# A change to a kernel

A Trainium2 kernel in raw Bass. Each change is traced through the code before it is run; then its result is given, and at the end why.

## The inputs

From the reference program:

~~~python
kernel_name = 'mk_seq_preln_d1_jaxref_r2_7df2fe'
_drawn_inputs = setup_inputs
def setup_inputs(seed: int=0):
    np.random.seed(seed)
    _w = jnp.asarray
    def _L0_attn_setup():
        import jax, jax.numpy as jnp
        import numpy as np
        from jax import lax
        N_EMBD = 512
        N_HEAD = 16
        HEAD_DIM = N_EMBD // N_HEAD
        EPS = 1e-06
        B, T = (4, 1024)
        def _feature_map(x):
            return jax.nn.elu(x) + 1.0
        key = jax.random.key(seed)
        ks = jax.random.split(key, 5)
        scale = 1.0 / np.sqrt(N_EMBD)
        return {'x': jax.random.normal(ks[0], (B, T, N_EMBD), jnp.float32), 'W_attn': jax.random.normal(ks[1], (N_EMBD, 3 * N_EMBD), jnp.float32) * scale, 'b_attn': jax.random.normal(ks[2], (3 * N_EMBD,), jnp.float32) * 0.01, 'W_proj': jax.random.normal(ks[3], (N_EMBD, N_EMBD), jnp.float32) * scale, 'b_proj': jax.random.normal(ks[4], (N_EMBD,), jnp.float32) * 0.01}
    _L0_attn_in = _L0_attn_setup()
    def _L0_ffn_setup():
        import jax, jax.numpy as jnp
        import numpy as np
        FP8_MAX = 448.0
        SCALE = 1.0
        _FP8_DTYPE = getattr(jnp, 'float8_e4m3fn', jnp.float16)
        def quantize_e4m3(t, scale):
            return jnp.clip(t / scale, -FP8_MAX, FP8_MAX).astype(_FP8_DTYPE)
        key = jax.random.key(seed)
        kx, kw = jax.random.split(key)
        B, N, C, F = (8, 2048, 512, 512)
        x = jax.random.normal(kx, (B, N, C), dtype=jnp.float32)
        weight = jax.random.normal(kw, (F, C), dtype=jnp.float32) * 0.02
        bias = jnp.zeros((F,), dtype=jnp.float32)
        return {'x': x, 'weight': weight, 'bias': bias}
    _L0_ffn_in = _L0_ffn_setup()
    _d = {'L0_attn_x': _L0_attn_in['x'], 'L0_attn_W_attn': _L0_attn_in['W_attn'], 'L0_attn_b_attn': _L0_attn_in['b_attn'], 'L0_attn_W_proj': _L0_attn_in['W_proj'], 'L0_attn_b_proj': _L0_attn_in['b_proj'], 'L0_ffn_weight': _L0_ffn_in['weight'], 'L0_ffn_bias': _L0_ffn_in['bias']}
    _x0 = _d['L0_attn_x']
    _d['L0_attn_x'] = jax.random.normal(jax.random.fold_in(jax.random.key(seed), 1), (8, 1024, 512), dtype=_x0.dtype)
    del _x0
    return _d
def setup_inputs(seed=0):
    import zlib
    import numpy as np
    out = dict(_drawn_inputs(seed))
    spreads = {'L0_ffn_bias': (0.0, 0.1)}
    factors = {'L0_attn_b_attn': 4.521, 'L0_attn_b_proj': 4.684}
    for name, (base, spread) in spreads.items():
        noise = np.random.default_rng([zlib.crc32(name.encode()), seed]).standard_normal(out[name].shape)
        drawn = base * np.exp(spread * noise) if base else spread * noise
        out[name] = jnp.asarray(drawn.astype(out[name].dtype))
    for name, factor in factors.items():
        out[name] = (out[name] * factor).astype(out[name].dtype)
    return out
~~~

## The kernel

This version passes the check below.

~~~python
from contextlib import ExitStack
import concourse.bass as bass
from concourse import mybir
ALU = mybir.AluOpType
ACT = mybir.ActivationFunctionType
AX = mybir.AxisListType
F32 = mybir.dt.float32
F32R = mybir.dt.float32r
F16 = mybir.dt.float16
BF16 = mybir.dt.bfloat16
F8 = mybir.dt.float8e4
I32 = mybir.dt.int32
D = 512
B = 8
T = 1024
P = 128
NT = B * T // P
NB = NT // 4
PER = T // P
LN_EPS = 1e-5
DEN_EPS = 1e-6
NX = 16
NR = 3
class Queues:
    ENGINES = ("pe", "act", "dve", "pool", "sp")
    def __init__(self):
        self.ops = {e: [] for e in self.ENGINES}
        self.count = {e: 0 for e in self.ENGINES}
    def do(self, eng, fn, *waits, tick=True):
        self.ops[eng].append((waits, fn, tick and (eng, 1)))
        if tick:
            self.count[eng] += 1
            return eng, self.count[eng]
        return None
    def dma(self, eng, fn, name, value, *waits):
        self.ops[eng].append((waits, fn, (name, 16)))
        return name, value
    def run(self, eng, e, sems):
        seen = {}
        for waits, fn, tick in self.ops[eng]:
            for name, value in waits:
                if seen.get(name, 0) < value:
                    e.wait_ge(sems[name], value)
                    seen[name] = value
            ins = fn(e)
            if tick:
                ins.then_inc(sems[tick[0]], tick[1])
def build(nc, x_d, wa_d, ba_d, wp_d, bp_d, wf_d, bf_d, out_d):
    ctx = ExitStack()
    with ctx:
        def sb(name, shape, dt):
            return ctx.enter_context(nc.sbuf_tensor(name, shape, dt))
        def psum(name):
            return ctx.enter_context(nc.psum_tensor(name, [P, 512], F32))
        xs = sb("xs", [P, NX, D], F32)
        xn = sb("xn", [P, 4, D], F32)
        xth = sb("xth", [P, 4, D], F16)
        xtl = sb("xtl", [P, 4, D], F16)
        qkv = [sb(f"qkv{i}", [P, 12, D], F32) for i in range(2)]
        ktok = sb("ktok", [P, 2, D], F32)
        rel = sb("rel", [P, 2, D], F32)
        sm = sb("sm", [P, 4, D], F32)
        state = sb("state", [P, 2, D], F32)
        delta = sb("delta", [P, D], F32)
        cum = sb("cum", [P, 2, D], F32)
        carry = sb("carry", [P, 4], F32)
        qc = sb("qc", [P, 4, D], F32)
        dene = sb("dene", [P, D], F32)
        rden = sb("rden", [P, 2, D], F32)
        y = sb("y", [P, D], F32)
        yh = sb("yh", [P, 2, D], F32R)
        yl = sb("yl", [P, 2, D], F32R)
        x2 = sb("x2", [P, 2, D], F32)
        x2t = sb("x2t", [P, 2, D], F8)
        o16 = sb("o16", [P, 2, D], F16)
        wh = sb("wh", [P, 4, 3 * D], F16)
        wl = sb("wl", [P, 4, 3 * D], F16)
        wph = sb("wph", [P, 4, D], F32R)
        wpl = sb("wpl", [P, 4, D], F32R)
        wft = sb("wft", [P, 4, D], BF16)
        causal = sb("causal", [P, P], BF16)
        blk = sb("blk", [P, P], F32)
        ident = sb("ident", [P, P], F32)
        bqk = sb("bqk", [P, 8], F32)
        bv = sb("bv", [P, D], F32)
        bp = sb("bp", [P, D], F32)
        bf = sb("bf", [P, D], F32)
        half = sb("half", [P, 1], F32)
        st1 = sb("st1", [P, 4, 12], F32)
        st2 = sb("st2", [P, 4, 12], F32)
        wm = sb("wm", [P, 8], F32)
        R = [psum(f"R{i}") for i in range(NR)]
        S = [psum(f"S{i}") for i in range(4)]
        Y = psum("Y")
        q = Queues()
        do = q.do
        dma_sems = ["wa", "wp", "wf", "bias"] + [f"xi{i}" for i in range(NX)] + [f"xo{i}" for i in range(NX)]
        sems = {n: ctx.enter_context(nc.semaphore(f"s_{n}")) for n in [*Queues.ENGINES, *dma_sems]}
        tok = {}
        ring = {"n": 0, "free": [()] * NR}
        def take():
            r = ring["n"] % NR
            ring["n"] += 1
            return r, ring["free"][r]
        def give(r, *tokens):
            ring["free"][r] = tokens
        def group(r, frees, mms, *waits):
            last = None
            for i, (o, a, b, start, stop) in enumerate(mms):
                last = do("pe", lambda e, o=o, a=a, b=b, s=start, t=stop: e.matmul(
                    o, a, b, start=s, stop=t, skip_group_check=True),
                    *(waits if i == 0 else ()), *(frees if i == 0 else ()), tick=i == len(mms) - 1)
            return last
        def transposes(r, frees, ins, *waits):
            last = None
            for i, a in enumerate(ins):
                last = do("pe", lambda e, a=a, i=i: e.transpose(R[r][:, i * P:(i + 1) * P], a, ident[:, :]),
                          *(waits if i == 0 else ()), *(frees if i == 0 else ()), tick=i == len(ins) - 1)
            return last
        def four(t):
            return t.rearrange("p (g m) -> p g m", g=4)
        def over(t):
            return t.unsqueeze(1).broadcast_to([P, 4, P])
        def load_x(m):
            i = m % NX
            waits = (tok["store", m - NX],) if m >= NX else ()
            tok["load", m] = q.dma("sp", lambda e: e.dma_start(xs[:, i, :], x_d[m * P:(m + 1) * P, :]),
                                   f"xi{i}", 16 * (m // NX + 1), *waits)
        raw = qkv[1][:, :, :].rearrange("p a n -> p (a n)").rearrange("p (k n) -> p k n", k=4)
        for m in range(4):
            load_x(m)
        tok["wa"] = q.dma("act", lambda e: e.dma_start(raw, wa_d.rearrange("(k p) n -> p k n", p=P)), "wa", 16)
        q.dma("act", lambda e: e.dma_start(bqk[:, :], ba_d[0:2 * D].rearrange("(i p) -> p i", p=P), allow_slow_non_contiguous=True), "bias", 16)
        q.dma("act", lambda e: e.dma_start(bv[:, :], ba_d[2 * D:3 * D].partition_broadcast(P)), "bias", 32)
        q.dma("act", lambda e: e.dma_start(bp[:, :], bp_d.partition_broadcast(P)), "bias", 48)
        tok["bias"] = q.dma("act", lambda e: e.dma_start(bf[:, :], bf_d.partition_broadcast(P)), "bias", 64)
        tok["wp"] = q.dma("act", lambda e: e.dma_start(sm[:, :, :], wp_d.rearrange("(k p) n -> p k n", p=P)),
                          "wp", 16)
        tok["wf"] = q.dma("act", lambda e: e.dma_start(qc[:, :, :], wf_d.rearrange("(k p) n -> p k n", p=P)),
                          "wf", 16)
        for m in range(4, 12):
            load_x(m)
        z = do("pool", lambda e: e.memset(ident[:, :], 0.0))
        tok["ident"] = do("pool", lambda e: e.affine_select(
            out=ident[:, :], in_=ident[:, :], compare_op=ALU.not_equal, fill=1.0, base=0,
            pattern=[[-1, P]], channel_multiplier=1), z)
        z = do("pool", lambda e: e.memset(causal[:, :], 1.0))
        tok["causal"] = do("pool", lambda e: e.affine_select(
            out=causal[:, :], in_=causal[:, :], compare_op=ALU.is_ge, fill=0.0, base=0,
            pattern=[[1, P]], channel_multiplier=-1), z)
        z = do("pool", lambda e: e.memset(blk[:, :], 0.0))
        for h in range(4):
            z = do("pool", lambda e, h=h: e.memset(blk[32 * h:32 * h + 32, 32 * h:32 * h + 32], 1.0), z)
        tok["blk"] = z
        def norm(src, dst, st, key, n, ready, reuse):
            row = st[:, n % 4, :]
            free = (tok[key, n - 4],) if n >= 4 else ()
            a = do("dve", lambda e: e.bn_stats(row[:, 0:6], src), ready, *free)
            a = do("dve", lambda e: e.bn_aggr(row[:, 6:8], row[:, 0:6]), a)
            do("dve", lambda e: e.tensor_scalar(row[:, 8:9], row[:, 6:7], -1.0, None, ALU.mult), a, tick=False)
            a = do("dve", lambda e: e.tensor_scalar(row[:, 9:10], row[:, 7:8], LN_EPS, None, ALU.add))
            a = do("pool", lambda e: e.tensor_tensor(row[:, 10:11], row[:, 9:10], half[:, :], ALU.pow), a, tok["half"])
            tok[key, n] = do("pool", lambda e: e.tensor_scalar(
                dst, src, row[:, 8:9], row[:, 10:11], ALU.add, ALU.mult), a, *reuse)
        def ln1(m):
            i = m % NX
            norm(xs[:, i, :], xn[:, m % 4, :], st1, "xn", m, tok["load", m],
                 (tok["t1", m - 4],) if m >= 4 else ())
            tok["xb", m] = do("pool", lambda e: e.tensor_tensor(xs[:, i, :], xs[:, i, :], bp[:, :], ALU.add),
                              tok["xn", m], tok["bias"])
        def t1(m):
            j, t = divmod(m, 4)
            r, free = take()
            tok["t1", m] = transposes(r, free, [xn[:, t, k * P:(k + 1) * P] for k in range(4)],
                                      tok["xn", m], tok["ident"])
            cols = slice(t * P, (t + 1) * P)
            reuse = (tok["qkv", j - 1, 8 + t],) if j else ()
            a = do("act", lambda e: e.activation(xth[:, :, cols], four(R[r][:, :]), ACT.Copy), tok["t1", m],
                   *reuse)
            b = do("dve", lambda e: e.tensor_tensor(xtl[:, :, cols], four(R[r][:, :]), xth[:, :, cols],
                                                    ALU.subtract), a, *reuse)
            tok["xt", m] = b
            give(r, a, b)
        def proj_qkv(j, i):
            dst = qkv[j % 2]
            r, free = take()
            mms = []
            last_use = (tok["av", 4 * j - 5],) if j >= 2 else ()
            if i < 8:
                cols = slice(i * P, (i + 1) * P)
                for k in range(4):
                    for a, b in ((wh, xth), (wh, xtl), (wl, xth)):
                        mms.append((R[r][:, :], a[:, k, cols], b[:, k, :], not mms, len(mms) == 11))
                tok["qkv", j, i] = group(r, free, mms, *(tok["xt", 4 * j + t] for t in range(4)), tok["w"])
                reuse = last_use + ((tok["qc", j - 2, i % 4],) if j >= 2 else ())
                e1 = do("act", lambda e: e.activation(dst[:, i, :], R[r][:, :], ACT.Exp, scale=wm[:, 5:6],
                                                      bias=bqk[:, i:i + 1]),
                        tok["qkv", j, i], tok["wm"], tok["bias"], *reuse)
                u = tok.get("nrel", 0)
                tok["nrel"] = u + 1
                a = do("act", lambda e: e.activation(rel[:, u % 2, :], R[r][:, :], ACT.Relu, scale=wm[:, 5:6],
                                                     bias=bqk[:, i:i + 1]),
                       *((tok["phi_n", u - 2],) if u >= 2 else ()))
                give(r, a)
                tok["phi", j, i] = tok["phi_n", u] = do("dve", lambda e: e.scalar_tensor_tensor(
                    dst[:, i, :], dst[:, i, :], 1.0, rel[:, u % 2, :], ALU.min, ALU.add), a)
            else:
                t = i - 8
                cols = slice(t * P, (t + 1) * P)
                for k in range(4):
                    for a, b in ((xth, wh), (xth, wl), (xtl, wh)):
                        mms.append((R[r][:, :], a[:, k, cols], b[:, k, 2 * D:], not mms, len(mms) == 11))
                tok["qkv", j, i] = group(r, free, mms, tok["xt", 4 * j + t], tok["w"])
                tok["v", j, t] = do("dve", lambda e: e.scalar_tensor_tensor(
                    dst[:, i, :], R[r][:, :], wm[:, 5:6], bv[:, :], ALU.mult, ALU.add),
                    tok["qkv", j, i], tok["wm"], tok["bias"], *last_use)
                give(r, tok["v", j, t])
        def denominators(j, g):
            src = qkv[j % 2]
            u = 4 * j + g
            c = cum[:, g % 2, :]
            start = 0.0 if j % 2 == 0 else carry[:, g:g + 1]
            a = do("dve", lambda e: e.tensor_tensor_scan(c, src[:, 4 + g, :], src[:, 4 + g, :], start,
                                                         ALU.add, ALU.bypass),
                   tok["phi", j, 4 + g], *((tok["qc_n", u - 2],) if u >= 2 else ()),
                   *((tok["carry", j - 1, g],) if j % 2 else ()))
            if j % 2 == 0:
                tok["carry", j, g] = do("dve", lambda e: e.tensor_copy(carry[:, g:g + 1], c[:, D - 1:D]), a)
                a = tok["carry", j, g]
            tok["qc", j, g] = tok["qc_n", u] = do("pool", lambda e: e.tensor_tensor(
                qc[:, g, :], c, src[:, g, :], ALU.mult), a, tok["phi", j, g],
                *((tok["den", 4 * j - 1],) if j else (tok["wft"],)))
        def parts(n):
            j, c = divmod(n, 4)
            return qkv[j % 2], j, c, slice(c * P, (c + 1) * P)
        def k_tokens(n):
            src, j, c, cols = parts(n)
            if n % PER == PER - 1:
                return
            r, free = take()
            a = transposes(r, free, [src[:, 4 + g, cols] for g in range(4)],
                           *(tok["phi", j, 4 + g] for g in range(4)))
            tok["ktok", n] = do("act", lambda e: e.activation(ktok[:, n % 2, :], R[r][:, :], ACT.Copy), a,
                                *((tok["delta", n - 2],) if ("delta", n - 2) in tok else ()))
            give(r, tok["ktok", n])
        def scores(n):
            src, j, c, cols = parts(n)
            mm = {}
            for g in range(4):
                for h in range(4):
                    rows = slice(32 * h, 32 * h + 32)
                    free = (tok["s_read", n - 1, h],) if n and g == 0 else ()
                    mm[h] = do("pe", lambda e, g=g, h=h, rows=rows: e.matmul(
                        S[h][:, g * P:(g + 1) * P], src[rows, 4 + g, cols], src[rows, g, cols],
                        start=True, stop=True),
                        tok["phi", j, g], tok["phi", j, 4 + g], *free, tick=g == 3)
            for h in range(4):
                reuse = (tok["av", n - 1],) if n else (tok["wpl"],)
                if h < 2:
                    tok["s_read", n, h] = tok["sm", n, h] = do("dve", lambda e, h=h: e.tensor_tensor(
                        four(sm[:, h, :]), four(S[h][:, :]), over(causal[:, :]), ALU.mult),
                        mm[h], tok["causal"], *reuse)
                else:
                    a = do("act", lambda e, h=h: e.activation(sm[:, h, :], S[h][:, :], ACT.Copy), mm[h], *reuse)
                    tok["s_read", n, h] = a
                    tok["sm", n, h] = do("pool", lambda e, h=h: e.affine_select(
                        out=four(sm[:, h, :]), in_=four(sm[:, h, :]), compare_op=ALU.is_ge, fill=0.0, base=0,
                        pattern=[[0, 4], [1, P]], channel_multiplier=-1), a)
        def update(n):
            src, j, c, cols = parts(n)
            if n % PER == PER - 1:
                return
            r, free = take()
            mms = [(R[r][:, g * P:(g + 1) * P], ktok[:, n % 2, g * P:(g + 1) * P],
                    src[:, 8 + c, g * P:(g + 1) * P], True, True) for g in range(4)]
            tok["delta", n] = group(r, free, mms, tok["ktok", n], tok["v", j, c])
            new = state[:, (n + 1) % 2, :]
            reuse = (tok["av", n - 1],) if n else ()
            if n % PER == 0:
                a = do("dve", lambda e: e.tensor_tensor(four(new), four(R[r][:, :]), over(blk[:, :]), ALU.mult),
                       tok["delta", n], tok["blk"], *reuse)
                tok["state", n + 1] = a
            else:
                a = do("dve", lambda e: e.tensor_tensor(four(delta[:, :]), four(R[r][:, :]), over(blk[:, :]),
                                                        ALU.mult),
                       tok["delta", n], *((tok["added"],) if "added" in tok else ()))
                tok["state", n + 1] = tok["added"] = do("pool", lambda e: e.tensor_tensor(
                    new, state[:, n % 2, :], delta[:, :], ALU.add), a, tok["state", n], *reuse)
            give(r, a)
        def den(n):
            src, j, c, cols = parts(n)
            r, free = take()
            mms = [(R[r][:, g * P:(g + 1) * P], blk[:, :], qc[:, g, cols], True, True) for g in range(4)]
            tok["den", n] = group(r, free, mms, tok["blk"], *(tok["qc", j, g] for g in range(4)))
            a = do("act", lambda e: e.activation(dene[:, :], R[r][:, :], ACT.Copy, bias=DEN_EPS), tok["den", n],
                   *((tok["rden", n - 1],) if n else ()))
            give(r, a)
            tok["rden", n] = do("dve", lambda e: e.reciprocal(rden[:, n % 2, :], dene[:, :]), a,
                                *((tok["y", n - 2],) if n >= 2 else ()))
        def values(n):
            src, j, c, cols = parts(n)
            first = n % PER == 0
            free = (tok["y", n - 1],) if n else ()
            if not first:
                for g in range(4):
                    do("pe", lambda e, g=g: e.matmul(
                        Y[:, g * P:(g + 1) * P], state[:, n % 2, g * P:(g + 1) * P], src[:, g, cols],
                        start=g == 0, stop=False, skip_group_check=True), tok["state", n], *free, tick=False)
            for g in range(4):
                for h in range(4):
                    col = (4 * g + h) * 32
                    a = do("pe", lambda e, g=g, h=h, col=col: e.matmul(
                        Y[32 * h:32 * h + 32, g * P:(g + 1) * P], src[:, 8 + c, col:col + 32],
                        sm[:, h, g * P:(g + 1) * P], start=first and g == 0, stop=True, skip_group_check=True),
                        tok["sm", n, h], tok["v", j, c], *free, tick=g == 3 and h == 3)
            tok["av", n] = a
            reuse = (tok["yl", n - 1], tok["yh", n - 1]) if n else ()
            tok["y", n] = do("dve", lambda e: e.tensor_tensor(y[:, :], Y[:, :], rden[:, n % 2, :], ALU.mult),
                             a, tok["rden", n], *reuse)
            reuse = (tok["proj", n - 2],) if n >= 2 else ()
            tok["yh", n] = do("act", lambda e: e.activation(yh[:, n % 2, :], y[:, :], ACT.Copy), tok["y", n], *reuse)
            tok["yl", n] = do("pool", lambda e: e.tensor_tensor(
                yl[:, n % 2, :], y[:, :], yh[:, n % 2, :].bitcast(F32), ALU.subtract), tok["yh", n], *reuse)
        def proj(n):
            r, free = take()
            mms = []
            for g in range(4):
                for a, b in ((yh, wph), (yh, wpl), (yl, wph)):
                    mms.append((R[r][:, :], a[:, n % 2, g * P:(g + 1) * P], b[:, g, :], not mms, len(mms) == 11))
            tok["proj", n] = group(r, free, mms, tok["yl", n], tok["wpl"])
            x = xs[:, n % NX, :]
            a = do("dve", lambda e: e.tensor_tensor(x, R[r][:, :], x, ALU.add), tok["proj", n], tok["xb", n])
            give(r, a)
            norm(x, x2[:, n % 2, :], st2, "x2", n, a, (tok["t2", n - 2],) if n >= 2 else ())
            tok["x1b", n] = do("pool", lambda e: e.tensor_tensor(x, x, bf[:, :], ALU.add), tok["x2", n])
        def t2(n):
            r, free = take()
            tok["t2", n] = transposes(r, free, [x2[:, n % 2, k * P:(k + 1) * P] for k in range(4)], tok["x2", n])
            tok["x2t", n] = do("act", lambda e: e.activation(x2t[:, n % 2, :], R[r][:, :], ACT.Copy, saturate=False),
                               tok["t2", n], *((tok["ffn", n - 2],) if n >= 2 else ()))
            give(r, tok["x2t", n])
        def ffn(n):
            r, free = take()
            mms = [(R[r][:, :], x2t[:, n % 2, k * P:(k + 1) * P], wft[:, k, :], k == 0, k == 3) for k in range(4)]
            tok["ffn", n] = group(r, free, mms, tok["x2t", n], tok["wft"])
            a = do("act", lambda e: e.activation(o16[:, n % 2, :], R[r][:, :], ACT.Copy), tok["ffn", n],
                   *((tok["out", n - 2],) if n >= 2 else ()))
            give(r, a)
            x = xs[:, n % NX, :]
            tok["out", n] = do("dve", lambda e: e.tensor_tensor(x, o16[:, n % 2, :], x, ALU.add), a, tok["x1b", n])
            tok["store", n] = q.dma("sp", lambda e: e.dma_start(out_d[n * P:(n + 1) * P, :], x),
                                    f"xo{n % NX}", 16 * (n // NX + 1), tok["out", n])
        flat = qkv[1][:, :, :].rearrange("p a n -> p (a n)")
        do("dve", lambda e: e.tensor_reduce(wm[:, 0:1], flat, AX.X, ALU.max), tok["wa"], tick=False)
        a = do("dve", lambda e: e.tensor_reduce(wm[:, 1:2], flat, AX.X, ALU.min))
        a = do("pool", lambda e: e.partition_all_reduce(wm[:, 2:4], wm[:, 0:2], P, bass.bass_isa.ReduceOp.absmax), a,
               tok["blk"])
        tok["half"] = do("pool", lambda e: e.memset(half[:, :], -0.5), a)
        for m in range(4):
            ln1(m)
        a = do("dve", lambda e: e.tensor_tensor(wm[:, 4:5], wm[:, 2:3], wm[:, 3:4], ALU.max), a)
        a = do("dve", lambda e: e.tensor_scalar(wm[:, 4:5], wm[:, 4:5], 2.0 ** -80, 2.0 ** 100, ALU.max, ALU.min), a)
        a = do("dve", lambda e: e.tensor_scalar(wm[:, 4:5].bitcast(I32), wm[:, 4:5].bitcast(I32), 0x7F800000, None,
                                                ALU.bitwise_and), a)
        tok["wm"] = do("dve", lambda e: e.tensor_scalar(wm[:, 5:6], wm[:, 4:5], 2.0 ** -13, None, ALU.mult), a)
        a = do("dve", lambda e: e.reciprocal(wm[:, 6:7], wm[:, 5:6]), tok["wm"])
        a = do("dve", lambda e: e.tensor_scalar(wh[:, :, :], raw, wm[:, 6:7], None, ALU.mult), a)
        tok["w"] = do("dve", lambda e: e.scalar_tensor_tensor(wl[:, :, :], raw, wm[:, 6:7], wh[:, :, :],
                                                              ALU.mult, ALU.subtract), a)
        for m in range(4):
            t1(m)
        a = do("act", lambda e: e.activation(wph[:, :, :], sm[:, :, :], ACT.Copy), tok["wp"])
        tok["wpl"] = do("dve", lambda e: e.tensor_tensor(wpl[:, :, :], sm[:, :, :], wph[:, :, :].bitcast(F32),
                                                         ALU.subtract), a)
        def ffn_weight():
            w = qc[:, :, :]
            lo = xn[:, 0, :].bitcast(F8).rearrange("p (k n) -> p k n", k=4)
            hi = xn[:, 1, :].bitcast(F8).rearrange("p (k n) -> p k n", k=4)
            tmp = qkv[1][:, 0:4, :]
            big = qkv[1][:, 4:8, :]
            free = [tok["t1", m] for m in range(4)]
            do("dve", lambda e: e.tensor_scalar(lo, w, 240.0, -240.0, ALU.min, ALU.max, saturate=False),
               tok["wf"], *free, tick=False)
            a = do("dve", lambda e: e.tensor_scalar(tmp, w, 0.5, 224.0, ALU.mult, ALU.min), tok["w"])
            a = do("dve", lambda e: e.tensor_scalar(hi, tmp, -224.0, None, ALU.max, saturate=False), a)
            b = do("dve", lambda e: e.tensor_tensor(big, w, w, ALU.mult))
            b = do("dve", lambda e: e.tensor_scalar(big, big, 128.0 * 128.0, None, ALU.is_gt), b)
            a = do("dve", lambda e: e.scalar_tensor_tensor(tmp, hi, 2.0, lo, ALU.mult, ALU.subtract), a)
            a = do("dve", lambda e: e.tensor_tensor(tmp, tmp, big, ALU.mult), a, b)
            a = do("dve", lambda e: e.tensor_tensor(w, tmp, lo, ALU.add), a)
            for k in range(4):
                r, free = take()
                b = transposes(r, free, [w[:, f, k * P:(k + 1) * P] for f in range(4)], a, tok["ident"])
                tok["wft"] = do("act", lambda e, r=r, k=k: e.activation(wft[:, k, :], R[r][:, :], ACT.Copy), b)
                give(r, tok["wft"])
        for i in range(6):
            proj_qkv(0, i)
        ffn_weight()
        for i in range(6, 12):
            proj_qkv(0, i)
        for m in range(4, 8):
            ln1(m)
        for g in range(4):
            denominators(0, g)
        for n in range(NT + 3):
            j, c = divmod(n, 4)
            if n < NT:
                more = j + 1 < NB
                if n + 12 < NT:
                    load_x(n + 12)
                if c == 0 and more:
                    for t in range(4):
                        t1(4 * j + 4 + t)
                if n + 8 < NT:
                    ln1(n + 8)
                k_tokens(n)
                scores(n)
                if more:
                    proj_qkv(j + 1, 3 * c)
                update(n)
                den(n)
                if more:
                    proj_qkv(j + 1, 3 * c + 1)
                values(n)
                if more:
                    proj_qkv(j + 1, 3 * c + 2)
                if c == 3 and more:
                    for g in range(4):
                        denominators(j + 1, g)
            if 3 <= n:
                ffn(n - 3)
            if 2 <= n < NT + 2:
                t2(n - 2)
            if 1 <= n < NT + 1:
                proj(n - 1)
        q.ops["sp"].append(([tok["store", n] for n in range(NT - NX, NT)], None, None))
        block = ctx.enter_context(nc.Block())
        @block.sync
        def _(e):
            last = q.ops["sp"].pop()
            q.run("sp", e, sems)
            for name, value in last[0]:
                e.wait_ge(sems[name], value)
        @block.scalar
        def _(e):
            q.run("act", e, sems)
        @block.vector
        def _(e):
            q.run("dve", e, sems)
        @block.gpsimd
        def _(e):
            q.run("pool", e, sems)
        @block.tensor
        def _(e):
            q.run("pe", e, sems)
_INS = ["L0_attn_x", "L0_attn_W_attn", "L0_attn_b_attn", "L0_attn_W_proj", "L0_attn_b_proj", "L0_ffn_weight",
        "L0_ffn_bias"]
def kernel(**inputs):
    import numpy as np
    import concourse.bacc as bacc
    from concourse.bass_utils import run_bass_kernel_spmd
    nc = bacc.Bacc("TRN2", target_bir_lowering=False, num_devices=1)
    arrays, args = {}, []
    for name in _INS:
        a = np.ascontiguousarray(inputs[name])
        if name == "L0_attn_x":
            a = a.reshape(B * T, D)
        arrays[f"in_{name}"] = a
        args.append(nc.dram_tensor(f"in_{name}", a.shape, mybir.dt.from_np(a.dtype), kind="ExternalInput").ap())
    args.append(nc.dram_tensor("out_0", (B * T, D), F32, kind="ExternalOutput").ap())
    build(nc, *args)
    r = run_bass_kernel_spmd(nc, [arrays], core_ids=[0])
    return r.results[0]["out_0"].reshape(B, T, D)
~~~

## The check

Each version is built for the chip and then run in the instruction-level simulator with its race detector on. The run must end, and the outputs must be finite and agree with the reference within bounds. A version can fail by a data race, a semaphore race, a deadlock, NaN or inf, wrong values, a read of memory that it has not written, or a refusal by the build. The simulator fills memory that was never written with NaN and refuses most reads of bytes that still belong to an earlier tile.

## Change 1, to the kernel above

~~~diff
--- before.py
+++ after.py
@@ -5,7 +5,6 @@
 ACT = mybir.ActivationFunctionType
 AX = mybir.AxisListType
 F32 = mybir.dt.float32
-F32R = mybir.dt.float32r
 F16 = mybir.dt.float16
 BF16 = mybir.dt.bfloat16
 F8 = mybir.dt.float8e4
@@ -68,15 +67,15 @@
         dene = sb("dene", [P, D], F32)
         rden = sb("rden", [P, 2, D], F32)
         y = sb("y", [P, D], F32)
-        yh = sb("yh", [P, 2, D], F32R)
-        yl = sb("yl", [P, 2, D], F32R)
+        yh = sb("yh", [P, 2, D], F16)
+        yl = sb("yl", [P, 2, D], F16)
         x2 = sb("x2", [P, 2, D], F32)
         x2t = sb("x2t", [P, 2, D], F8)
         o16 = sb("o16", [P, 2, D], F16)
         wh = sb("wh", [P, 4, 3 * D], F16)
         wl = sb("wl", [P, 4, 3 * D], F16)
-        wph = sb("wph", [P, 4, D], F32R)
-        wpl = sb("wpl", [P, 4, D], F32R)
+        wph = sb("wph", [P, 4, D], F16)
+        wpl = sb("wpl", [P, 4, D], F16)
         wft = sb("wft", [P, 4, D], BF16)
         causal = sb("causal", [P, P], BF16)
         blk = sb("blk", [P, P], F32)
@@ -88,13 +87,15 @@
         half = sb("half", [P, 1], F32)
         st1 = sb("st1", [P, 4, 12], F32)
         st2 = sb("st2", [P, 4, 12], F32)
-        wm = sb("wm", [P, 8], F32)
+        wm = sb("wm", [P, 24], F32)
         R = [psum(f"R{i}") for i in range(NR)]
         S = [psum(f"S{i}") for i in range(4)]
         Y = psum("Y")
+        UP_W, UP_P = wm[:, 16:17], wm[:, 17:18]
+        UN_W, UN_V, UN_P = wm[:, 14:15], wm[:, 22:23], wm[:, 23:24]
         q = Queues()
         do = q.do
-        dma_sems = ["wa", "wp", "wf", "bias"] + [f"xi{i}" for i in range(NX)] + [f"xo{i}" for i in range(NX)]
+        dma_sems = ["wa0", "wa1", "wa2", "wa3", "wp", "wf", "bias"] + [f"xi{i}" for i in range(NX)] + [f"xo{i}" for i in range(NX)]
         sems = {n: ctx.enter_context(nc.semaphore(f"s_{n}")) for n in [*Queues.ENGINES, *dma_sems]}
         tok = {}
         ring = {"n": 0, "free": [()] * NR}
@@ -129,13 +130,15 @@
         raw = qkv[1][:, :, :].rearrange("p a n -> p (a n)").rearrange("p (k n) -> p k n", k=4)
         for m in range(4):
             load_x(m)
-        tok["wa"] = q.dma("act", lambda e: e.dma_start(raw, wa_d.rearrange("(k p) n -> p k n", p=P)), "wa", 16)
+        for k in range(4):
+            tok["wa", k] = q.dma("act", lambda e, k=k: e.dma_start(raw[:, k, :], wa_d[k * P:(k + 1) * P, :]),
+                                 f"wa{k}", 16)
+        tok["wp"] = q.dma("act", lambda e: e.dma_start(sm[:, :, :], wp_d.rearrange("(k p) n -> p k n", p=P)),
+                          "wp", 16)
         q.dma("act", lambda e: e.dma_start(bqk[:, :], ba_d[0:2 * D].rearrange("(i p) -> p i", p=P), allow_slow_non_contiguous=True), "bias", 16)
         q.dma("act", lambda e: e.dma_start(bv[:, :], ba_d[2 * D:3 * D].partition_broadcast(P)), "bias", 32)
         q.dma("act", lambda e: e.dma_start(bp[:, :], bp_d.partition_broadcast(P)), "bias", 48)
         tok["bias"] = q.dma("act", lambda e: e.dma_start(bf[:, :], bf_d.partition_broadcast(P)), "bias", 64)
-        tok["wp"] = q.dma("act", lambda e: e.dma_start(sm[:, :, :], wp_d.rearrange("(k p) n -> p k n", p=P)),
-                          "wp", 16)
         tok["wf"] = q.dma("act", lambda e: e.dma_start(qc[:, :, :], wf_d.rearrange("(k p) n -> p k n", p=P)),
                           "wf", 16)
         for m in range(4, 12):
@@ -152,6 +155,7 @@
         for h in range(4):
             z = do("pool", lambda e, h=h: e.memset(blk[32 * h:32 * h + 32, 32 * h:32 * h + 32], 1.0), z)
         tok["blk"] = z
+        tok["half"] = do("pool", lambda e: e.memset(half[:, :], -0.5), z)
         def norm(src, dst, st, key, n, ready, reuse):
             row = st[:, n % 4, :]
             free = (tok[key, n - 4],) if n >= 4 else ()
@@ -191,14 +195,14 @@
                 for k in range(4):
                     for a, b in ((wh, xth), (wh, xtl), (wl, xth)):
                         mms.append((R[r][:, :], a[:, k, cols], b[:, k, :], not mms, len(mms) == 11))
-                tok["qkv", j, i] = group(r, free, mms, *(tok["xt", 4 * j + t] for t in range(4)), tok["w"])
+                tok["qkv", j, i] = group(r, free, mms, *(tok["xt", 4 * j + t] for t in range(4)), tok["w", i // 4])
                 reuse = last_use + ((tok["qc", j - 2, i % 4],) if j >= 2 else ())
-                e1 = do("act", lambda e: e.activation(dst[:, i, :], R[r][:, :], ACT.Exp, scale=wm[:, 5:6],
+                e1 = do("act", lambda e: e.activation(dst[:, i, :], R[r][:, :], ACT.Exp, scale=UN_W,
                                                       bias=bqk[:, i:i + 1]),
-                        tok["qkv", j, i], tok["wm"], tok["bias"], *reuse)
+                        tok["qkv", j, i], tok["scales"], tok["bias"], *reuse)
                 u = tok.get("nrel", 0)
                 tok["nrel"] = u + 1
-                a = do("act", lambda e: e.activation(rel[:, u % 2, :], R[r][:, :], ACT.Relu, scale=wm[:, 5:6],
+                a = do("act", lambda e: e.activation(rel[:, u % 2, :], R[r][:, :], ACT.Relu, scale=UN_W,
                                                      bias=bqk[:, i:i + 1]),
                        *((tok["phi_n", u - 2],) if u >= 2 else ()))
                 give(r, a)
@@ -210,10 +214,10 @@
                 for k in range(4):
                     for a, b in ((xth, wh), (xth, wl), (xtl, wh)):
                         mms.append((R[r][:, :], a[:, k, cols], b[:, k, 2 * D:], not mms, len(mms) == 11))
-                tok["qkv", j, i] = group(r, free, mms, tok["xt", 4 * j + t], tok["w"])
+                tok["qkv", j, i] = group(r, free, mms, tok["xt", 4 * j + t], tok["w", 2])
                 tok["v", j, t] = do("dve", lambda e: e.scalar_tensor_tensor(
-                    dst[:, i, :], R[r][:, :], wm[:, 5:6], bv[:, :], ALU.mult, ALU.add),
-                    tok["qkv", j, i], tok["wm"], tok["bias"], *last_use)
+                    dst[:, i, :], R[r][:, :], UN_V, bv[:, :], ALU.mult, ALU.add),
+                    tok["qkv", j, i], tok["scales"], tok["bv"], *last_use)
                 give(r, tok["v", j, t])
         def denominators(j, g):
             src = qkv[j % 2]
@@ -320,7 +324,7 @@
             reuse = (tok["proj", n - 2],) if n >= 2 else ()
             tok["yh", n] = do("act", lambda e: e.activation(yh[:, n % 2, :], y[:, :], ACT.Copy), tok["y", n], *reuse)
             tok["yl", n] = do("pool", lambda e: e.tensor_tensor(
-                yl[:, n % 2, :], y[:, :], yh[:, n % 2, :].bitcast(F32), ALU.subtract), tok["yh", n], *reuse)
+                yl[:, n % 2, :], y[:, :], yh[:, n % 2, :], ALU.subtract), tok["yh", n], *reuse)
         def proj(n):
             r, free = take()
             mms = []
@@ -329,7 +333,8 @@
                     mms.append((R[r][:, :], a[:, n % 2, g * P:(g + 1) * P], b[:, g, :], not mms, len(mms) == 11))
             tok["proj", n] = group(r, free, mms, tok["yl", n], tok["wpl"])
             x = xs[:, n % NX, :]
-            a = do("dve", lambda e: e.tensor_tensor(x, R[r][:, :], x, ALU.add), tok["proj", n], tok["xb", n])
+            a = do("dve", lambda e: e.scalar_tensor_tensor(x, R[r][:, :], UN_P, x, ALU.mult, ALU.add),
+                   tok["proj", n], tok["xb", n])
             give(r, a)
             norm(x, x2[:, n % 2, :], st2, "x2", n, a, (tok["t2", n - 2],) if n >= 2 else ())
             tok["x1b", n] = do("pool", lambda e: e.tensor_tensor(x, x, bf[:, :], ALU.add), tok["x2", n])
@@ -350,28 +355,50 @@
             tok["out", n] = do("dve", lambda e: e.tensor_tensor(x, o16[:, n % 2, :], x, ALU.add), a, tok["x1b", n])
             tok["store", n] = q.dma("sp", lambda e: e.dma_start(out_d[n * P:(n + 1) * P, :], x),
                                     f"xo{n % NX}", 16 * (n // NX + 1), tok["out", n])
-        flat = qkv[1][:, :, :].rearrange("p a n -> p (a n)")
-        do("dve", lambda e: e.tensor_reduce(wm[:, 0:1], flat, AX.X, ALU.max), tok["wa"], tick=False)
-        a = do("dve", lambda e: e.tensor_reduce(wm[:, 1:2], flat, AX.X, ALU.min))
-        a = do("pool", lambda e: e.partition_all_reduce(wm[:, 2:4], wm[:, 0:2], P, bass.bass_isa.ReduceOp.absmax), a,
-               tok["blk"])
-        tok["half"] = do("pool", lambda e: e.memset(half[:, :], -0.5), a)
+        def pow2(dst, src, *waits):
+            return do("dve", lambda e: e.tensor_scalar(dst.bitcast(I32), src.bitcast(I32), 0x7F800000, None,
+                                                       ALU.bitwise_and), *waits)
+        def scales():
+            b = tok["wp"]
+            for k in range(4):
+                do("dve", lambda e, k=k: e.tensor_reduce(wm[:, k:k + 1], raw[:, k, :], AX.X, ALU.max,
+                                                         apply_absolute_value=True), tok["wa", k], tick=False)
+            do("dve", lambda e: e.tensor_reduce(wm[:, 4:5], bv[:, :], AX.X, ALU.max, apply_absolute_value=True),
+               tok["bias"], tick=False)
+            a = do("dve", lambda e: e.tensor_reduce(wm[:, 7:8], sm[:, :, :].rearrange("p k n -> p (k n)"), AX.X,
+                                                    ALU.max, apply_absolute_value=True), b)
+            a = do("dve", lambda e: e.tensor_reduce(wm[:, 6:7], wm[:, 0:4], AX.X, ALU.max), a)
+            a = do("pool", lambda e: e.partition_all_reduce(wm[:, 8:10], wm[:, 6:8], P,
+                                                            bass.bass_isa.ReduceOp.absmax), a, tok["blk"])
+            tok["reduced"] = a
+            a = do("dve", lambda e: e.tensor_scalar(wm[:, 10:12], wm[:, 8:10], 2.0 ** -80, 2.0 ** 80, ALU.max,
+                                                    ALU.min), a)
+            a = pow2(wm[:, 12:14], wm[:, 10:12], a)
+            a = do("dve", lambda e: e.tensor_scalar(wm[:, 14:16], wm[:, 12:14], 2.0 ** -13, None, ALU.mult), a)
+            tok["up"] = do("dve", lambda e: e.reciprocal(wm[:, 16:18], wm[:, 14:16]), a)
+            a = do("dve", lambda e: e.scalar_tensor_tensor(wm[:, 18:19], wm[:, 12:13], 2.0 * D, wm[:, 4:5],
+                                                           ALU.mult, ALU.add))
+            a = pow2(wm[:, 19:20], wm[:, 18:19], a)
+            a = do("dve", lambda e: e.tensor_scalar(wm[:, 20:21], wm[:, 19:20], 2.0 ** -14, None, ALU.mult), a)
+            a = do("dve", lambda e: e.reciprocal(wm[:, 21:22], wm[:, 20:21]), a)
+            do("dve", lambda e: e.tensor_tensor(wm[:, 22:23], wm[:, 14:15], wm[:, 21:22], ALU.mult), a, tick=False)
+            do("dve", lambda e: e.tensor_tensor(wm[:, 23:24], wm[:, 15:16], wm[:, 20:21], ALU.mult), tick=False)
+            tok["scales"] = tok["bv"] = do("dve", lambda e: e.tensor_scalar(bv[:, :], bv[:, :], wm[:, 21:22], None,
+                                                                            ALU.mult))
         for m in range(4):
             ln1(m)
-        a = do("dve", lambda e: e.tensor_tensor(wm[:, 4:5], wm[:, 2:3], wm[:, 3:4], ALU.max), a)
-        a = do("dve", lambda e: e.tensor_scalar(wm[:, 4:5], wm[:, 4:5], 2.0 ** -80, 2.0 ** 100, ALU.max, ALU.min), a)
-        a = do("dve", lambda e: e.tensor_scalar(wm[:, 4:5].bitcast(I32), wm[:, 4:5].bitcast(I32), 0x7F800000, None,
-                                                ALU.bitwise_and), a)
-        tok["wm"] = do("dve", lambda e: e.tensor_scalar(wm[:, 5:6], wm[:, 4:5], 2.0 ** -13, None, ALU.mult), a)
-        a = do("dve", lambda e: e.reciprocal(wm[:, 6:7], wm[:, 5:6]), tok["wm"])
-        a = do("dve", lambda e: e.tensor_scalar(wh[:, :, :], raw, wm[:, 6:7], None, ALU.mult), a)
-        tok["w"] = do("dve", lambda e: e.scalar_tensor_tensor(wl[:, :, :], raw, wm[:, 6:7], wh[:, :, :],
-                                                              ALU.mult, ALU.subtract), a)
         for m in range(4):
             t1(m)
-        a = do("act", lambda e: e.activation(wph[:, :, :], sm[:, :, :], ACT.Copy), tok["wp"])
-        tok["wpl"] = do("dve", lambda e: e.tensor_tensor(wpl[:, :, :], sm[:, :, :], wph[:, :, :].bitcast(F32),
-                                                         ALU.subtract), a)
+        scales()
+        for i in range(3):
+            cols = slice(i * D, (i + 1) * D)
+            a = do("act", lambda e, cols=cols: e.activation(wh[:, :, cols], raw[:, :, cols], ACT.Copy, scale=UP_W),
+                   tok["up"])
+            tok["w", i] = do("dve", lambda e, cols=cols: e.scalar_tensor_tensor(
+                wl[:, :, cols], raw[:, :, cols], UP_W, wh[:, :, cols], ALU.mult, ALU.subtract), a)
+        a = do("act", lambda e: e.activation(wph[:, :, :], sm[:, :, :], ACT.Copy, scale=UP_P), tok["up"])
+        tok["wpl"] = do("dve", lambda e: e.scalar_tensor_tensor(wpl[:, :, :], sm[:, :, :], UP_P, wph[:, :, :],
+                                                                ALU.mult, ALU.subtract), a)
         def ffn_weight():
             w = qc[:, :, :]
             lo = xn[:, 0, :].bitcast(F8).rearrange("p (k n) -> p k n", k=4)
@@ -381,7 +408,7 @@
             free = [tok["t1", m] for m in range(4)]
             do("dve", lambda e: e.tensor_scalar(lo, w, 240.0, -240.0, ALU.min, ALU.max, saturate=False),
                tok["wf"], *free, tick=False)
-            a = do("dve", lambda e: e.tensor_scalar(tmp, w, 0.5, 224.0, ALU.mult, ALU.min), tok["w"])
+            a = do("dve", lambda e: e.tensor_scalar(tmp, w, 0.5, 224.0, ALU.mult, ALU.min), tok["w", 2])
             a = do("dve", lambda e: e.tensor_scalar(hi, tmp, -224.0, None, ALU.max, saturate=False), a)
             b = do("dve", lambda e: e.tensor_tensor(big, w, w, ALU.mult))
             b = do("dve", lambda e: e.tensor_scalar(big, big, 128.0 * 128.0, None, ALU.is_gt), b)
@@ -396,10 +423,12 @@
         for i in range(6):
             proj_qkv(0, i)
         ffn_weight()
-        for i in range(6, 12):
+        for i in range(6, 8):
             proj_qkv(0, i)
-        for m in range(4, 8):
-            ln1(m)
+        for t in range(4):
+            ln1(4 + t)
+            proj_qkv(0, 8 + t)
+            t1(4 + t)
         for g in range(4):
             denominators(0, g)
         for n in range(NT + 3):
@@ -408,25 +437,34 @@
                 more = j + 1 < NB
                 if n + 12 < NT:
                     load_x(n + 12)
-                if c == 0 and more:
-                    for t in range(4):
-                        t1(4 * j + 4 + t)
+                ahead = c == 3 and j + 2 < NB
                 if n + 8 < NT:
                     ln1(n + 8)
                 k_tokens(n)
                 scores(n)
+                if ahead:
+                    t1(4 * j + 8)
                 if more:
                     proj_qkv(j + 1, 3 * c)
+                if ahead:
+                    t1(4 * j + 9)
                 update(n)
                 den(n)
                 if more:
                     proj_qkv(j + 1, 3 * c + 1)
+                if c == 3 and more:
+                    for g in range(2):
+                        denominators(j + 1, g)
+                if ahead:
+                    t1(4 * j + 10)
                 values(n)
                 if more:
                     proj_qkv(j + 1, 3 * c + 2)
                 if c == 3 and more:
-                    for g in range(4):
+                    for g in range(2, 4):
                         denominators(j + 1, g)
+                if ahead:
+                    t1(4 * j + 11)
             if 3 <= n:
                 ffn(n - 3)
             if 2 <= n < NT + 2:
~~~

### Trace

1. Hunks in order.
 - F32R is dropped. `yh`, `yl`, `wph` and `wpl` become F16.
 - `wm` grows to 24 columns, with aliases UP_W=16, UP_P=17, UN_W=14, UN_V=22, UN_P=23.
 - Semaphore `wa` becomes `wa0..wa3`. The weight load becomes four DMAs, and the `wp` DMA moves earlier.
 - The `half` memset moves before `norm`.
 - `proj_qkv` waits `tok["w", i // 4]` and `tok["scales"]`; V uses UN_V and `tok["bv"]`.
 - `yl` loses its bitcast. `proj` multiplies by UN_P.
 - `scales()` replaces the old scale chain. `wh`/`wl` are made in three column parts.
 - `ffn_weight` waits `tok["w", 2]`.
 - The prologue interleaves `ln1`, V projections and `t1(4..7)`. In the loop `t1` runs a block ahead at c=3, and `denominators` is split 2+2 around `values`.

2. Space: `yh`/`yl` fall from 4 KiB to 2 KiB each and `wph`/`wpl` from 8 to 4, while `wm` gains 64 bytes. The total shrinks.

3. DMA counts. Can a partly landed chunk satisfy a wait? Each `wa{k}` has one DMA and is waited at 16. `bias` still has four DMAs, and every waiter uses 64, the full sum. The Trainium skill's DMA page says only the full count means all data landed, and these waits use it.

4. Who writes each `wm` column before its first read?
 - 0..3: reductions of raw chunk k, each waiting `tok["wa", k]`, unticked. 4: max of |bv| after bias 64. 7: max of |sm| after `wp`, ticked.
 - 6: reads 0:4 and waits that tick. The four reductions precede it on the strict FIFO vector queue, so the later tick covers them.
 - 8:10: Pool reduces 6:8, waiting column 6's tick, which also covers 7.
 - 10:12 waits Pool; 12:14 waits 10:12; 14:16 waits 12:14; 16:18 waits 14:16 and becomes `tok["up"]`.
 - 18 has no wait of its own and reads 12 and 4. The instruction writing 14:16 already waited for 12:14, and column 4 lies behind earlier waited ticks. Closed.
 - 19, 20 and 21 each wait the previous tick. 22 reads 14 and 21 and waits 21. 23 reads 15 and 20, both waited for already.
 - `bv` is scaled by 21 in place. Its earlier reader, the column 4 reduction, is covered by those same waits. The tick is `tok["scales"]`, behind 22 and 23.

5. Readers of the aliases. ACT Exp waits `tok["scales"]`; Relu follows on the same queue. V waits `tok["scales"]`. `proj` names no scale token, so is UN_P ordered? Vector waited `tok["scales"]` at `proj_qkv(0, 8)`, ahead of any `proj`. ACT waits `tok["up"]` for `wh`; `wl` waits that ACT token, hence `up`.

6. Scale algebra. V is stored as psum·UN_W·wm21 + bv·wm21. Values are linear in V and `rden` does not involve V, so y is scaled by wm21. `proj` gives y·wm21·Wp·UP_P, and UN_P = wm15·wm20 undoes both factors. Could fp16 overflow? |xn·w| over 512 terms is at most 512·max|w|, since a normalised row has norm near 22.6. wm12 is at least half the maximum, so 1024·wm12 covers it; flooring to a power of two loses at most another factor 2, so |v| stays below about 2^15, and y, an average with positive weights, likewise. Weights lie below 2^14. Hi plus lo keeps about 22 bits, and the typical y near 128 leaves its lo part in normal range. Precision holds.

7. Operand legality. F16 against F16 in `proj` is uniform; before, both sides were F32R. Pool subtracts F16 from F32 into F16; its ordinary elementwise path computes in fp32. A Copy activation with a per-partition scale is a form ACTIVATE offers, with immediate default bias. `apply_absolute_value=True` is a builder argument that the Trainium skill does not describe; nothing printed contradicts it. The two-column `bitcast(I32)` keeps shape.

8. Scratch reuse. `raw` lies in `qkv[1]`; `tmp`/`big` overwrite slots 0..7. Are the ACT reads of raw finished? `tok["w", 2]` waits the third ACT part, and ACT is FIFO; the `wl` reads precede on Vector. `sm`: the first score writes wait `tok["wpl"]`, after both readers of the raw projection weights. `lo`/`hi` lie in `xn[0]`/`xn[1]`: `ln1(4)` writes `xn[0]` on Pool after a Vector token queued behind the last `lo` read. First writes of `qkv[1]` by ACT: PE waits `xt` 4..7, Vector tokens later than all `ffn_weight` Vector work.

9. `t1` ahead: does it overwrite `xth` columns still being read?
 - Prologue t=0: `proj_qkv(0, 8)` is emitted, then `t1(4)` with reuse `tok["qkv", 0, 8]`. Products i<8 read all columns but precede product 8 on PE, whose matmuls complete in order.
 - n=3 (j=0, c=3): `t1(8)` needs `qkv(1,8)`, emitted at n=2. `t1(9)` follows product 9, `t1(10)` product 10, `t1(11)` product 11.
 - Middle, n=31 (j=7): `t1(36..39)` follow products (8,8..11).
 - Last, n=55 (j=13): `t1(60..63)`; `ln1(63)` is emitted in the same trip. Block 15 is covered. For j=14 `ahead` is false.
 - `ln1(n+8)` needs `t1(n+4)`: n=0 needs `t1(4)` from the prologue; n=4 needs `t1(8)` from n=3. The keys exist.

10. Deadlock. In the prologue PE waits `xn(4)`, made by Vector and Pool from `load(4)` and `t1(0)`, both earlier. `half` now depends only on `blk`. `t1(0..3)` need no weights. Each ring `take` is paired with a `give` in its function, freed by instructions following that group. No backward edge appears.

11. Split denominators. At n=3, g=0,1 need `phi(1,0)`, `phi(1,1)`, `phi(1,4)` and `phi(1,5)`, products emitted by n=1. `qc` waits `den(3)`, already emitted. The scans' reuse of `cum` waits `qc_n` 2 and 3, complete without `values(3)`. g=2 later waits `qc_n` 4, which needs `den(3)`, not `values(3)`. Pool's `sm` masks for n=3 come earlier in its queue, so `values` is not held behind a cycle.

12. Weighing: no fault found. The riskiest new access is `t1`'s early overwrite of `xth`/`xtl`, closed by `reuse = (tok["qkv", j - 1, 8 + t],) if j else ()`. The residual doubt is builder acceptance of the new arguments. The forecast is a pass.

Verdict before the run: it passes the check (chance of passing: 88 in 100).

### Result

The version passed the check.

## Why change 1 passed

A near version failed with a data race:

~~~text
RaceCondition: Serialization hazard (Pool instruction with Q7 core 0 writing SBUF partitions 96-111 then Pool instruction with Q7 core 6 writing SBUF partitions 96-111): the earlier instruction is Pool instruction #15 and engine Pool is only synchronized with Pool instructions through #14 when the current instruction issues; two Q7 cores both reading, or both writing, the same 16 SBUF partitions at the same time can corrupt data and hang the Pool engine (seen on trn2 hardware). Make the Pool engine wait for the earlier instruction's completion before it issues the current one.
Earlier instruction:
[cut]
~~~

From that version to this one:

~~~diff
--- before.py
+++ after.py
@@ -152,9 +152,9 @@
             out=causal[:, :], in_=causal[:, :], compare_op=ALU.is_ge, fill=0.0, base=0,
             pattern=[[1, P]], channel_multiplier=-1), z)
-        tok["half"] = do("pool", lambda e: e.memset(half[:, :], -0.5))
         z = do("pool", lambda e: e.memset(blk[:, :], 0.0))
         for h in range(4):
             z = do("pool", lambda e, h=h: e.memset(blk[32 * h:32 * h + 32, 32 * h:32 * h + 32], 1.0), z)
         tok["blk"] = z
+        tok["half"] = do("pool", lambda e: e.memset(half[:, :], -0.5), z)
         def norm(src, dst, st, key, n, ready, reuse):
             row = st[:, n % 4, :]
~~~

The easiest place to break is the Pool queue around `blk`. The loop's last memset, `blk[32 * h:32 * h + 32, ...]` with h = 3, starts at partition 96, so Q7 core 0 writes partitions 96 to 111. A following Pool instruction over all 128 partitions writes them with core 6. The message gives the rule: Pool must wait for the earlier one's completion before issuing the later.

In the kernel before the change the next Pool instruction was `partition_all_reduce`, which waits `tok["blk"]`. The change moves it behind `ln1`. Now the next one is the `half` memset, and its `z` argument is that wait. Every Pool instruction after it starts at partition 0, so the core map does not change again.

In the near version `half` was set before `blk`, without `z`. The first Pool instruction after the loop was then `ln1(0)`'s `ALU.pow`, waiting a Vector token and a `tok["half"]` older than `blk`. That fits "only synchronized with Pool instructions through #14": #15 is the h = 3 memset, the only Pool instruction that starts at partition 96, and its own `z` covered the memset before it. The printed message cuts the later instruction's name, but the code leaves only the `pow`: it is next on the queue, and the Pool instruction after it waits for the `pow`'s own token, whose count includes the memset.

On a chip. No chip run of this version is shown, and a pass in the simulator leaves that open.

The trace in hindsight. The forecast was right, but no step reached the place that the near version shows to be fragile. Step 10 notes "`half` now depends only on `blk`" and uses it for deadlock alone; the same `z` is what separates two Q7 cores on partitions 96 to 111. Step 12 names `t1`'s overwrite as riskiest; its closing line is correct. Step 8's "both readers of the raw projection weights" miscounts: the column 7 reduction in `scales()` is a third reader of `sm`, but it precedes `wpl` on the Vector queue, so the step's conclusion stands. Step 6's "typical y near 128" is a guess at the size after averaging, not derived. The result settles step 7's doubt over `apply_absolute_value=True` for the build, and the precision question for these inputs.

To carry over. When a change moves Pool work near memsets that start at partition 32, 64 or 96, find the next Pool instruction on the queue that touches those partitions from another start, and check that a wait covers the last of those memsets.
